# A change to a kernel

A Trainium2 kernel in raw Bass. Each change is traced through the code before it is run; then its result is given, and at the end why.

## The inputs

From the reference program:

~~~python
kernel_name = 'mk_gps_d4_gnn_r8_b511d7'
~~~

The reference program's inputs, by name, type and shape:

~~~text
x: float32 [512, 768]
src: int32 [8704]
dst: int32 [8704]
edge_attr_256: float32 [8704, 256]
edge_type_3: int32 [8704]
edge_type_4: int32 [8704]
L0_gnn_Wn: float32 [768, 768]
L0_gnn_bn: float32 [768]
L0_gnn_We: float32 [768, 256]
L0_gnn_be: float32 [768]
L0_gnn_W1: float32 [3, 768, 1536]
L0_gnn_b1: float32 [3, 768]
L0_gnn_ln_g: float32 [3, 768]
L0_gnn_ln_b: float32 [3, 768]
L0_gnn_W2: float32 [3, 768, 768]
L0_gnn_b2: float32 [3, 768]
L0_gnn_Wqkv: float32 [2304, 768]
L0_gnn_bqkv: float32 [2304]
L0_gnn_Wo: float32 [768, 768]
L0_gnn_bo: float32 [768]
L0_mix_qkv_w: float32 [2304, 768]
L0_mix_qkv_b: float32 [2304]
L0_mix_proj_w: float32 [768, 768]
L0_mix_proj_b: float32 [768]
L0_mix_rf: float32 [256, 96]
L0_ffn_Ws: float32 [768, 8]
L0_ffn_bs: float32 [8]
L0_ffn_W1: float32 [8, 768, 384]
L0_ffn_b1: float32 [8, 384]
L0_ffn_W2: float32 [8, 384, 768]
L0_ffn_b2: float32 [8, 768]
L1_gnn_W1: float32 [3, 768, 768]
L1_gnn_q1: float32 [768, 4]
L1_gnn_k1: float32 [768, 4]
L1_gnn_b1: float32 [768]
L1_gnn_W2: float32 [3, 768, 768]
L1_gnn_q2: float32 [768, 1]
L1_gnn_k2: float32 [768, 1]
L1_gnn_b2: float32 [768]
L1_mix_W_qkv: float32 [768, 2304]
L1_mix_W_proj: float32 [768, 768]
L1_mix_b_proj: float32 [768]
L1_mix_gamma: float32 [768]
L1_mix_beta: float32 [768]
L1_mix_random_features: float32 [256, 64]
L1_ffn_in_weight: float32 [384, 768]
L1_ffn_in_bias: float32 [384]
L1_ffn_out_weight: float32 [384, 768]
L2_gnn_W1: float32 [4, 768, 768]
L2_gnn_root1: float32 [768, 768]
L2_gnn_b1: float32 [768]
L2_gnn_W2: float32 [4, 768, 768]
L2_gnn_root2: float32 [768, 768]
L2_gnn_b2: float32 [768]
L2_gnn_W3: float32 [4, 768, 768]
L2_gnn_root3: float32 [768, 768]
L2_gnn_b3: float32 [768]
L2_mix_w_qkv: float32 [768, 2304]
L2_mix_w_proj: float32 [768, 768]
L2_mix_b_proj: float32 [768]
L2_ffn_Wg: float32 [768, 8]
L2_ffn_W1: float32 [8, 768, 384]
L2_ffn_b1: float32 [8, 384]
L2_ffn_W2: float32 [8, 384, 768]
L2_ffn_b2: float32 [8, 768]
L3_gnn_W_fc: float32 [64, 64]
L3_gnn_attn_l: float32 [12, 64]
L3_gnn_attn_r: float32 [12, 64]
L3_gnn_W_res: float32 [64, 64]
L3_mix_w_qkv: float32 [768, 2304]
L3_mix_w_proj: float32 [768, 768]
L3_mix_b_proj: float32 [768]
L3_ffn_gate_weight: float32 [16, 768]
L3_ffn_Wg: float32 [16, 3072, 768]
L3_ffn_Wu: float32 [16, 3072, 768]
L3_ffn_Wd: float32 [16, 768, 3072]
L3_ffn_Ws_g: float32 [1536, 768]
L3_ffn_Ws_u: float32 [1536, 768]
L3_ffn_Ws_d: float32 [768, 1536]
~~~

## The kernel

This version passes the check below. Parts that the changes do not touch are left out, as marked.

~~~python
import numpy as np
import concourse.bass as bass
from concourse import mybir
from contextlib import ExitStack, contextmanager
N, D, P = 512, 768, 128
E, EC = 8704, 8704 // 128
KC, NT = D // P, N // P
H8, D8 = 8, 96
M_RF = 256
SLOT, RING = 1024, 6
NB = 4
ME, MF = 8, 384
# ... lines 13 to 15 left out
MOE_AT = {"moe0": 122, "moe2": 353}
MOE_BIAS = {"moe0": "L0_ffn_b1", "moe2": "L2_ffn_b1"}
MOE_TILES = 6 * ME
# ... lines 19 to 22 left out
NPAIR = NE // 2
FB, FC = FX // 512, FX // P
XSLOT, XRING = KC * 512, 6
SHARED = 1536
SHARED_UP, SHARED_DOWN, SRING = 425, 449, 8
UNITS, SHARED_FIRST = 18, 16
DOWN = [[0, 1], [2], [3, 4], [5], [6, 7], [8], [9, 10], [11]]
REL3, REL4 = 3, 4
NEVER = -1e30
PACK, GROUPS = 5120, [(0, EC // 2), (EC // 2, EC)]
FEAT_PARTS = [(0, 8), (8, 24), (24, 44), (44, EC)]
BATCHES = EC // 4
PACKED = [(0, 1), (2, 3), (0, 1)]
SHIFT = EC // 2 * P // 2
# ... lines 37 to 42 stand in the diff
        ("L0_mix_bv", D, P), ("L0_mix_proj_b", D, P), ("L0_ffn_b1", ME * MF, P), ("L1_gnn_b1", D, P),
        ("L1_gnn_b2", D, P), ("L1_mix_b_proj", D, P), ("L1_mix_gamma", D, P), ("L1_mix_beta", D, P),
# ... lines 45 to 50 left out
    at, out = 0, {}
# ... lines 52 to 55 left out
class Tally:
    around = None
    def __init__(self, sem, known):
        self.sem, self.known, self.found = sem, dict(known), known
        self.n, self.loop, self.final = 0, None, bool(known)
    def tick(self, label=None):
        self.n += 1
        if label is not None:
            self.found[label] = (self.n, self.loop[0] if self.loop else None)
        return 1
    def now(self, ahead=0):
        if not self.loop:
            return self.n + ahead
        name, it = self.loop
        return it * self.known.get(("step", name), 1) + (self.n + ahead)
    def at(self, label, back=0):
        n, name = self.known[label] if self.final else (1, None)
        if name is None:
            return n
        step, times = self.known[("step", name)], self.known[("times", name)]
        if Tally.around and Tally.around[0] == name:
            return Tally.around[1] * step + (n - back * step)
        return n + (times - 1) * step
def program(nc, io, tables):
    f32, bf16, f16, i32 = mybir.dt.float32, mybir.dt.bfloat16, mybir.dt.float16, mybir.dt.int32
    ALU, ACT, AX = mybir.AluOpType, mybir.ActivationFunctionType, mybir.AxisListType
    ctx = ExitStack()
    with ctx:
        def sb(name, shape, dt=f32):
            return ctx.enter_context(nc.sbuf_tensor(name, list(shape), dt))
        def sem(name):
            return ctx.enter_context(nc.semaphore(name))
# ... lines 88 to 94 stand in the diff
            if c is None:
                return v.rearrange("p (a b) -> p a b", a=a)
            return v.rearrange("p (a b c) -> p a b c", a=a, b=b)
        def chunks(kb, n=KC):
            return area(kb, n, N)
        def tokens(kb):
            return area(kb, NT, D)
        def heads96(kb):
            return area(kb, H8, N, rows=D8)
        cnt = [area(CNT + 8 * r, NT, N) for r in range(4)]
        XT, XN = chunks(XT_), chunks(XN_)
        ring = area(WR_, RING, SLOT)
        qk = [area(QK_, 4, N), area(T_, 4, N)]
        sq, centred = chunks(T_), chunks(T_ + 12)
        iota_i = area(QK_ + 2, 1, N)[:, 0, :].bitcast(i32)
        iota_h = area(QK_ + 7, 1, N // 2)[:, 0, :].bitcast(f16)
# ... lines 111 to 119 stand in the diff
        fresh = [area(B_, NT, N), area(B_ + 8, NT, N), area(B_ + 16, NT, N), area(T_ + 8, NT, N)]
        late_sum, late_high = area(E_, NT, N), area(E_ + 8, NT, N)
        first_sum, first_high = [fresh[0], fresh[2], cnt[0]], [fresh[1], fresh[3], area(T_, NT, N)]
        probs, probs_t = area(T_, NT, N), area(T_ + 8, NT, N)
# ... lines 124 to 156 left out
        x_rows = tokens(T_)
# ... lines 158 to 164 left out
        rf0 = sb("rf0", (P, M_RF))
        small = {name: rf0[0:D8, :] if name == "rf0" else sb(name, shape) for name, shape in SMALL}
        logit_w = {heads: sb(f"logit_w{heads}", (P, 2, KC) if heads == 1 else (P, KC, 2 * heads)) for _, _, heads in LOGITS}
        ident, ones = sb("ident", [P, P]), sb("ones", [P, P])
# ... lines 169 to 175 stand in the diff
        down8 = sb("down8", [P, ME])
        key_of = sb("key_of", [96, 24], bf16)
        stat = sb("stat", [P, 256])
        comb, gate_exp, by_expert = (sb(n, [P, NT, ME]) for n in ("comb", "gate_exp", "by_expert"))
# ... lines 180 to 190 left out
        bank = [ctx.enter_context(nc.psum_tensor(f"bank{i}", [P, 512], f32)) for i in range(8)]
        tally = {n: Tally(sem(n), tables.setdefault(n, {})) for n in
                 ("bank_full", "bank_free", "tile_free", "x_tile_free", "agg_done", "act_done", "dve_done", "pool_done")}
        bank_full, bank_free, tile_free, x_tile_free, agg_done, act_done, dve_done, pool_done = (tally[n] for n in tally)
# ... lines 195 to 198 left out
        feat_in = [sem(f"feat_in{i}") for i in range(4)]
        onehot_ready, onehot_used = sem("onehot_ready"), sem("onehot_used")
        spilled = [sem(f"spilled{r}") for r in range(REL4 + 1)]
        moe_w_in = [sem(f"moe_w_in{i}") for i in range(6)]
        moe_b_in, packed = [sem(f"moe_b_in{i}") for i in range(3)], [sem("packed0"), sem("packed1")]
# ... lines 204 to 210 stand in the diff
        moe_bias_parts = nc.dram_tensor("moe_bias_parts", (2, ME, 3, BIAS), bf16, kind="Internal").ap()
        moe_up = nc.dram_tensor("moe_up", (2, ME, P, KC * MF), f32, kind="Internal").ap()
        moe_down = nc.dram_tensor("moe_down", (2, ME, P, KC * MF), f32, kind="Internal").ap()
        reloaded, out_done = [sem("reloaded4"), sem("reloaded1")], sem("out_done")
        def col(name, i, rows=P):
            at = cols_at[name] + i
# ... lines 217 to 222 stand in the diff
            with eng.Fori(0, times) as it:
                for t in mine:
# ... lines 225 to 227 left out
            for t, start in zip(mine, starts):
                step = t.n - start
# ... lines 230 to 257 left out
        PIECES = [[(3 * h // 2, slice(0, P)), (3 * h // 2 + 1, slice(0, 64))] if h % 2 == 0 else
                  [(3 * h // 2, slice(64, P)), (3 * h // 2 + 1, slice(0, P))] for h in range(4)]
        RGAT1, RGAT2, GAT = ("rgat1", 4, 3), ("rgat2", 1, 3), ("gat", 12, 1)
        block = ctx.enter_context(nc.Block())
        @block.sync
# ... lines 263 to 269 stand in the diff
                layer, at = divmod(n - 2 * KC, 3 * KC + 2)
                if n >= 2 * KC and layer < 3:
# ... lines 272 to 275 left out
            def weight_loads(start, stop, skipped):
                for n in range(max(start, RING), stop):
                    sp.wait_ge(tile_free.sem, n - RING + 1)
# ... lines 279 to 304 left out
                        sp.wait_ge(bank_full.sem, bank_full.at((tag, "rows", KC - 1)))
# ... lines 306 to 314 left out
            first, second, last = MOE_AT["moe0"], MOE_AT["moe2"] - MOE_TILES, SHARED_UP - 2 * MOE_TILES
# ... lines 316 to 330 left out
        def _(pool):
# ... lines 332 to 352 left out
            nc.gpsimd.affine_select(out=ident[:, :], in_=ident[:, :], compare_op=ALU.not_equal, fill=1.0,
                                                   base=0, pattern=[[-1, P]], channel_multiplier=1).then_inc(
# ... lines 355 to 364 left out
            nc.gpsimd.affine_select(out=before_me[:, :], in_=before_me[:, :], compare_op=ALU.is_gt, fill=0.0,
                                    base=0, pattern=[[1, P]], channel_multiplier=-1).then_inc(
# ... lines 367 to 372 left out
            for by_dst, by_src, heads in LOGITS:
                for j, name in enumerate((by_dst, by_src)):
                    if heads == 1:
                        pool.dma_start(logit_w[1][:, j, :], io[name].rearrange("p k a -> p (k a)")).then_inc(small_in, 16)
                    else:
                        pool.dma_start(logit_w[heads][:, :, j * heads:(j + 1) * heads], io[name]).then_inc(small_in, 16)
            pool.wait_ge(small_in, 16 * (len(SMALL) + 2 * len(LOGITS)))
            pool.wait_ge(pool_done.sem, pool_done.at("before_me"))
            nc.gpsimd.memset(rf0[D8:P, :], -0.5 / 32).then_inc(pool_done.sem, pool_done.tick("rf0_rows"))
            pool.wait_ge(pool_done.sem, pool_done.at("rf0_rows"))
            nc.gpsimd.memset(small["rf1"][64:128, 0, :], -0.5).then_inc(pool_done.sem, pool_done.tick("rf1_upper"))
# ... lines 384 to 397 stand in the diff
            def moe(tag):
                nth = 1 + (tag == "moe2")
                pool.wait_ge(dve_done.sem, dve_done.at((tag, "slots")))
                pool.wait_ge(bank_free.sem, bank_free.at((tag, "rows", KC - 1)))
# ... lines 402 to 437 left out
            nc.gpsimd.memset(v_ones0[:, :, :, D8:P], 1.0).then_inc(pool_done.sem, pool_done.tick("ones0"))
            moe("moe0")
            pool.wait_ge(dve_done.sem, dve_done.at(("moe0_x", KC - 1)))
            nc.gpsimd.memset(v_ones1[:, :, :, 64:P], 1.0).then_inc(pool_done.sem, pool_done.tick("ones1"))
# ... lines 442 to 447 stand in the diff
            pool.wait_ge(dve_done.sem, dve_done.at(("xy", KC - 1)))
            for n, (c, kind) in enumerate(shared_tiles):
# ... lines 450 to 452 left out
                to = shared_ring[:, n % SRING, :]
                if kind < 2:
                    pool.dma_start(to, io["weights"][SHARED_UP + 2 * c + kind, :, 0:D]).then_inc(shared_in[n % SRING], 16)
# ... lines 456 to 460 left out
        def _(pe):
# ... lines 462 to 471 left out
            def open_bank():
                if bank_full.loop or bank_full.n >= NB:
                    pe.wait_ge(bank_free.sem, bank_full.now(1 - NB))
                return bank[bank_full.n % NB]
            def group(out, pairs, last=True):
                pairs = list(pairs)
                for n, (lhsT, rhs) in enumerate(pairs):
                    end = n == len(pairs) - 1
                    ins = mm(out, lhsT, rhs, n == 0, end, last and end)
                return ins
# ... lines 482 to 486 left out
                    value = it * (16 * (tile_free.known.get(("step", name), RING) // RING)) + value
# ... lines 488 to 495 left out
            def linear(label, n_out, tiles, moving, ready=None, width=P, extra=None, squares_of=None):
                total = sum(n for n, _ in tiles) + (extra is not None)
                for m in range(n_out):
                    out = open_bank()[0:width, :]
                    k = 0
                    for n, rows in tiles:
                        slot = take_tile()
                        for j in range(n):
                            if m == 0 and ready:
                                ready(k)
                            k += 1
                            ins = mm(out, ring[0:rows, slot, j * width:(j + 1) * width], moving(k - 1),
                                     k == 1, k == total, k == total)
                        if k < total - (extra is not None):
                            state["pending"] = tile_free
                    if extra is not None:
                        ins = mm(out, ring[0:ME, slot, KC * P:KC * P + P], extra, False, True, True)
                    state["pending"] = tile_free
                    ins.then_inc(bank_full.sem, bank_full.tick((label, m)))
                    if m == 1 and squares_of:
                        pe.wait_ge(dve_done.sem, dve_done.at((squares_of, "sq_part")))
                        mm(bank[6][:, :], ones[:, :], mean[:, :], last=True).then_inc(
                            agg_done.sem, agg_done.tick((squares_of, "var")))
# ... lines 519 to 544 left out
                    pe.wait_ge(dve_done.sem, dve_done.at((label, "part")))
# ... lines 546 to 568 left out
            def aggregate(label, node_rows, counts):
                for m in range(KC):
                    out = open_bank()
                    ins = group(out[:, :], [(node_rows[:, t, m * P:(m + 1) * P], counts[:, t, :]) for t in range(NT)])
                    ins.then_inc(bank_full.sem, bank_full.tick((label, m)))
            x_n = lambda k: XN[:, k, :]
            of = lambda source: (lambda k: source[:, k, :])
            WHOLE, BY96 = [(KC, P)], [(H8, D8)]
            pe.wait_ge(x_in, 16)
            pe.wait_ge(pool_done.sem, pool_done.at("consts"))
            for n in range(BATCHES):
# ... lines 580 to 589 stand in the diff
                elif n == 10:
                    square_sums("ln0")
            for p in range(len(PACKED)):
                for g, (start, stop) in enumerate(GROUPS):
                    n = len(GROUPS) * p + g
                    banks = bank[:4] if n % 2 == 0 else bank[4:]
                    if n >= 2:
                        pe.wait_ge(act_done.sem, act_done.at(("group", n - 2)))
# ... lines 598 to 611 left out
            pe.wait_ge(act_done.sem, act_done.at(("group", len(GROUPS) * len(PACKED) - 2)))
# ... lines 613 to 621 left out
                ins.then_inc(bank_full.sem, bank_full.tick(("degree", r)))
# ... lines 623 to 667 left out
            def performer96():
# ... lines 669 to 678 left out
                for h in range(H8):
# ... lines 680 to 687 left out
                    for j in range(2):
                        out = open_bank()
                        for t in (2 * j, 2 * j + 1):
                            node = slice(t * P, (t + 1) * P)
# ... lines 692 to 722 left out
                    ins.then_inc(bank_full.sem, bank_full.tick((tag, "rows", n)))
# ... lines 724 to 814 left out
            def performer64():
# ... lines 816 to 818 left out
                for p in range(KC):
# ... lines 820 to 824 left out
                    for s in range(2):
# ... lines 826 to 829 left out
                        for j in range(2):
                            out = open_bank()
                            for t in (2 * j, 2 * j + 1):
                                node = slice(t * P, (t + 1) * P)
# ... lines 834 to 937 left out
            def elu_attention():
# ... lines 939 to 941 left out
                for p in range(KC):
# ... lines 943 to 962 left out
                    for j in range(2):
                        out = open_bank()
                        mm(out[:, :], kv_diag[:, j, :], own[:, 0, :], last=True).then_inc(
# ... lines 966 to 972 stand in the diff
                for m in range(KC):
                    out = open_bank()
                    for t in range(NT):
                        ins = mm(out[:, t * P:(t + 1) * P], XN[:, m, t * P:(t + 1) * P], None, last=t == NT - 1, transpose=True)
# ... lines 977 to 985 stand in the diff
                pe.wait_ge(bank_free.sem, bank_free.at(("nodes0", k)))
            pe.wait_ge(dve_done.sem, dve_done.at("counts_looped"))
            for n in range(3):
                tok, agg, hidden, relu = (("%s_%d" % (name, n)) for name in ("tok0", "agg0", "h0", "relu0"))
# ... lines 990 to 992 left out
                linear(hidden, KC, WHOLE * 2, lambda k: (chunks(A_) if k < KC else chunks(C_))[:, k % KC, :],
                       lambda k: pe.wait_ge(dve_done.sem, dve_done.at((agg + "_sum", k - KC))) if k >= KC else None)
# ... lines 995 to 1002 left out
            rgat(RGAT2, of(rgat1_out), WHOLE, lambda k: pe.wait_ge(dve_done.sem, dve_done.at(("rgat1", "elu", k))))
            norm_sums("ln3", XT, after(dve_done, "rgat2_x"))
            linear("f1_up", MF // P, WHOLE, of(centred), lambda k: pe.wait_ge(dve_done.sem, dve_done.at(("ln3", "d", k))), squares_of="ln3")
# ... lines 1006 to 1012 stand in the diff
            rgcn_layer("rgcnb", lambda m: pe.wait_ge(dve_done.sem, dve_done.at((("rgcn", "x"), m))))
            experts_of_one("moe2", "ln5", "routb_x", small["L2_Ws"], None)
            def graph_attention():
                ft_t, ft_rows = chunks(B_), tokens(A_)
# ... lines 1017 to 1041 left out
                    ins.then_inc(bank_full.sem, bank_full.tick((tag, "agg", m)))
# ... lines 1043 to 1199 left out
        def _(act):
            ev_reader = [None, None]
            def filled():
                return bank[bank_free.n % NB]
            def linear(label, n_out, dst, func=ACT.Identity, bias=None, width=P, scale=1.0, before=None):
                for m in range(n_out):
                    act.wait_ge(bank_full.sem, bank_free.now(1))
                    src = filled()
                    if before:
                        before(m)
                    how = {} if bias is None else {"bias": bias(m)}
                    nc.scalar.activation(dst(m), src[0:width, :], func, scale=scale, **how).then_inc(
                            bank_free.sem, bank_free.tick((label, m)))
# ... lines 1213 to 1226 left out
            def to_tokens(label, dst):
                flat = dst.rearrange("p t f -> p (t f)")
# ... lines 1229 to 1232 left out
            def norm(label, values):
# ... lines 1234 to 1242 left out
            def of(dst):
                return lambda m: dst[:, m, :]
# ... lines 1245 to 1248 left out
            for g, (start, stop) in enumerate(FEAT_PARTS):
                act.dma_start(feats[:, start:stop, :], io["feats"][:, start:stop, :]).then_inc(feat_in[g], 16)
            act.wait_ge(cols_in, 16)
            act.wait_ge(pool_done.sem, pool_done.at("consts"))
            nc.scalar.activation(warm_col[:, :], eps_col[:, :], ACT.Sqrt).then_inc(act_done.sem, act_done.tick())
            def first_bits(n):
                if n in [start // 4 for start, _ in FEAT_PARTS]:
                    act.wait_ge(feat_in[[start // 4 for start, _ in FEAT_PARTS].index(n)], 16)
                if n >= 3:
# ... lines 1258 to 1270 stand in the diff
                        nc.scalar.activation(sq[:, k, :], XN[:, k, :], ACT.Square).then_inc(act_done.sem, act_done.tick(("ln0", "sq", k)))
                elif n == 12:
                    act.wait_ge(agg_done.sem, agg_done.at(("ln0", "var")))
                    nc.scalar.activation(rstd[:, :], bank[6][:, :], ACT.Sqrt, scale=1.0 / D, bias=eps_col[:, :]).then_inc(
                        act_done.sem, act_done.tick(("ln0", "std")))
            act.wait_ge(onehot_used, EC)
# ... lines 1277 to 1285 left out
                    act.wait_ge(dve_done.sem, dve_done.at(("unpacked", p - 1)))
                for c in range(NT):
                    nc.scalar.activation(high[:, c, :], banks[c][:, :], ACT.Identity, scale=1.0 / PACK, bias=round_col[:, :]).then_inc(
                        act_done.sem, act_done.tick(("rounded", n)))
                    nc.scalar.activation(total[:, c, :], banks[c][:, :], ACT.Identity, bias=shift_col[:, :]).then_inc(
                        act_done.sem, act_done.tick(("group", n)))
                act.wait_ge(act_done.sem, act_done.at(("rounded", n)))
# ... lines 1293 to 1298 left out
            for c in range(NT):
                act.wait_ge(bank_full.sem, bank_free.now(1))
                nc.scalar.activation(cnt[2][:, c, :], filled()[:, :], ACT.Identity).then_inc(
# ... lines 1302 to 1314 stand in the diff
                def queries_and_keys(h):
                    for j, (name, b) in enumerate((("aq", "L0_gnn_bq"), ("ak", "L0_gnn_bk"))):
# ... lines 1317 to 1335 left out
            def performer96():
# ... lines 1337 to 1349 left out
                for m in range(KC):
                    act.wait_ge(bank_full.sem, bank_free.now(1))
                    src = filled()[:, :].rearrange("p (t f) -> p t f", t=NT)
                    first, split = m * P // D8, D8 - m * P % D8
# ... lines 1354 to 1389 left out
            def experts_of_one(tag, ln, func):
                def rows(n):
                    flat = moe_rows.rearrange("p t f -> p (t f)")
                    act.wait_ge(bank_full.sem, bank_free.now(1))
                    nc.scalar.activation(flat[:, n * 4 * P:(n + 1) * 4 * P], filled()[:, :], ACT.Identity).then_inc(
                        bank_free.sem, bank_free.tick((tag, "rows", n)))
# ... lines 1396 to 1564 left out
            def elu_attention():
# ... lines 1566 to 1575 left out
                for p in range(KC):
# ... lines 1577 to 1591 left out
                    nc.scalar.activation(chunks(A_)[:, p, :], filled()[:, :], ACT.Identity).then_inc(
# ... lines 1593 to 1595 left out
                    ev_free(p % 2, ("e_att", p))
                    nc.scalar.activation(EV[:, p % 2, :], src[:, :], ACT.Identity).then_inc(
# ... lines 1598 to 1610 stand in the diff
            linear("edge_part", KC, of(chunks(D_)))
            for done in spilled:
# ... lines 1613 to 1667 left out
                        bank_free.sem, bank_free.tick((tag, "agg", m)))
# ... lines 1669 to 1790 left out
        def _(dve):
# ... lines 1792 to 1796 left out
                        dve_done.sem, dve_done.tick((label, "part")))
            def norm(label, src, dst):
# ... lines 1799 to 1820 left out
                v.reciprocal(rstd[:, :], rstd[:, :]).then_inc(dve_done.sem, dve_done.tick((label, "rstd")))
                dve.wait_ge(dve_done.sem, dve_done.at((label, "rstd")))
# ... lines 1823 to 1843 left out
            def edge_kinds():
                for p, (first, second) in enumerate(PACKED):
# ... lines 1846 to 1848 left out
                    v.tensor_scalar(edge_f[:, 5, :], kinds, float(first), None, ALU.is_equal).then_inc(dve_done.sem, dve_done.tick())
# ... lines 1850 to 1853 left out
            def key(n, c):
                if isinstance(c, int):
                    return edge_f[:, n, c:c + 1]
                return edge_f[:, n, bass.ds(c, 1)]
# ... lines 1858 to 1873 stand in the diff
                    add_up("ln0", XT, n + 1)
                elif n == 5:
                    edge_kinds()
                elif n in (6, 7, 8):
                    dve.wait_ge(agg_done.sem, agg_done.at(("ln0", "sum")))
                    for k in (2 * n - 12, 2 * n - 11):
                        v.scalar_tensor_tensor(XN[:, k, :], bank[7][:, :], -1.0 / D, XT[:, k, :], ALU.mult, ALU.add).then_inc(
# ... lines 1881 to 1892 left out
            def unpacked(p, step):
# ... lines 1894 to 1901 left out
                    v.tensor_tensor(low, low, late_sum, ALU.add).then_inc(dve_done.sem, dve_done.tick(("unpacked", p)))
            def all_counts(p, step):
                low, high = fresh[2 * p], fresh[2 * p + 1]
                dve.wait_ge(dve_done.sem, dve_done.at(("unpacked", p)))
# ... lines 1906 to 1912 left out
            for p in range(len(PACKED)):
                a, b_ = (0, 1) if p < 2 else (1, 0)
                for c in range(EC):
# ... lines 1916 to 1918 left out
                    v.tensor_scalar(onehot_b[:, done % AHEAD, :], iota_h, key(b_, c), key(2 + p, c),
                                    ALU.is_equal, ALU.mult).then_inc(onehot_ready, 1)
# ... lines 1921 to 1924 left out
                    if c == 56:
                        low_part(first_sum[p], first_high[p], 2 * p)
# ... lines 1927 to 1942 stand in the diff
                own = slice(c * P, (c + 1) * P)
                v.tensor_tensor(EV[:, 0, own], ident[:, :], EV[:, 1, own], ALU.mult).then_inc(dve_done.sem, dve_done.tick())
            dve.wait_ge(dve_done.sem, dve_done.now())
            for c in range(NT):
                own = slice(c * P, (c + 1) * P)
                v.tensor_tensor(cnt[3][:, c, own], cnt[3][:, c, own], EV[:, 0, own], ALU.add).then_inc(
# ... lines 1949 to 1997 left out
            def experts_of_one(tag, ln):
# ... lines 1999 to 2004 left out
                first, rank, over, slot = (stat[:, a:a + NT] for a in (16, 20, 24, 28))
# ... lines 2006 to 2084 left out
                for p in range(SETS):
# ... lines 2086 to 2090 left out
                    for half in range(2):
                        dve.wait_ge(agg_done.sem, agg_done.at((tag, "down", p) if half else (tag, "down0", p)))
                        part = slice(half * MF, half * MF + MF)
# ... lines 2094 to 2140 left out
            def edge_weights(tag, h, relations, eps_add, at):
# ... lines 2142 to 2146 left out
                op, by = (ALU.add, 1e-16) if eps_add else (ALU.max, 1e-30)
# ... lines 2148 to 2168 left out
            def split_keys(tag, heads, r):
                rows = 2 * heads
                own, first, middle = qkrow[0:rows, r, :], key_bits[0:rows, r, :], key_middle[0:rows, :]
# ... lines 2172 to 2219 left out
            def elu_attention():
# ... lines 2221 to 2231 left out
                for p in range(KC):
                    if p + 1 < KC:
# ... lines 2234 to 2239 stand in the diff
                v.tensor_scalar(stat[0:D8, 32 + 8 * j:40 + 8 * j], cols[0:D8, at:at + H8], float(D8) ** -0.5, None, ALU.mult).then_inc(
                        dve_done.sem, dve_done.tick("scaled_bias"))
# ... lines 2242 to 2246 left out
            for n in range(3):
                for m in range(KC):
# ... lines 2249 to 2254 stand in the diff
                norm("lnh_%d" % n, chunks(B_), chunks(B_))
                for m in range(KC):
                    dve.wait_ge(bank_free.sem, bank_free.at(("w2_%d" % n, m)))
                    v.tensor_tensor(chunks(A_)[:, m, :], chunks(A_)[:, m, :], chunks(C_)[:, m, :], ALU.add).then_inc(
# ... lines 2259 to 2273 left out
            for m in range(KC):
# ... lines 2275 to 2277 left out
                v.scalar_tensor_tensor(XT[:, m, :], EV[:, m % 2, :], col("L1_gnn_b2", m), XT[:, m, :], ALU.add, ALU.add).then_inc(
# ... lines 2279 to 2282 left out
            times_rstd("f1_up_x", chunks(A_), MF // P, "f1_up")
            residual("f1", before="ln4")
            centre("ln4", True)
# ... lines 2286 to 2295 stand in the diff
                tag, heads, relations = GAT
                def joined(m):
                    x = chunks(D_)[:, m, :]
                    dve.wait_ge(bank_free.sem, bank_free.at((tag, "z", m)))
                    v.tensor_tensor(x, x, EV[:, m % 2, :], ALU.mult).then_inc(dve_done.sem, dve_done.tick())
                    dve.wait_ge(dve_done.sem, dve_done.now())
                    v.tensor_tensor(x, x, chunks(C_)[:, m, :], ALU.add).then_inc(dve_done.sem, dve_done.tick())
# ... lines 2303 to 2430 left out
    return np.concatenate(per, axis=1).reshape(-1, P, SLOT)
# ... lines 2432 to 2480 left out
def expert_tiles(a):
    flat = np.empty((NPAIR, 36, P, XSLOT), np.float32)
# ... lines 2483 to 2492 left out
    own = {"L0_gnn_bq": bq[0], "L0_gnn_bk": bq[1], "L0_gnn_bv": bq[2], "L0_mix_bq": mq[0], "L0_mix_bk": mq[1],
           "L0_mix_bv": mq[2], "L2_gnn_b": np.concatenate([a["L2_gnn_b" + l] for l in "123"])}
# ... lines 2495 to 2510 left out
def kernel(**inputs):
# ... lines 2512 to 2530 left out
    for _ in range(2):
        nc = bacc.Bacc("TRN2", target_bir_lowering=False, num_devices=1)
        io = {k: nc.dram_tensor("in_" + k, v.shape, mybir.dt.from_np(v.dtype), kind="ExternalInput").ap()
              for k, v in arrays.items()}
        io["scratch"] = nc.dram_tensor("scratch", (REL4 + 1, P, NT, N), mybir.dt.float32, kind="Internal").ap()
        io["out"] = nc.dram_tensor("out", (P, KC, N), mybir.dt.float32, kind="ExternalOutput").ap()
# ... lines 2537 to 2541 left out
~~~

## The check

Each version is built for the chip and then run in the instruction-level simulator with its race detector on. The run must end, and the outputs must be finite and agree with the reference within bounds. A version can fail by a data race, a semaphore race, a deadlock, NaN or inf, wrong values, a read of memory that it has not written, or a refusal by the build. The simulator fills memory that was never written with NaN and refuses most reads of bytes that still belong to an earlier tile.

## Change 1, to the kernel above

~~~diff
--- before.py
+++ after.py
@@ -37,6 +37,7 @@
 AHEAD = 12
 FILL = 5
 ROUND = 1.5 * 2 ** 23
+EXACT = 4096.0
 COLS = [("L0_gnn_bn", D, P), ("L0_gnn_be", D, P), ("L0_gnn_b1", 3 * D, P), ("L0_gnn_ln_g", 3 * D, P),
         ("L0_gnn_ln_b", 3 * D, P), ("L0_gnn_b2", 3 * D, P), ("L0_gnn_bq", D, D8), ("L0_gnn_bk", D, D8),
         ("L0_gnn_bv", D, P), ("L0_gnn_bo", D, P), ("L0_mix_bq", D, D8), ("L0_mix_bk", D, D8),
@@ -88,7 +89,11 @@
         KB = 256
         CNT, A_, B_, C_, D_, XN_, T_, QK_, PQ_, XT_, WR_, E_, F_, END = (
             0, 32, 44, 56, 68, 80, 92, 108, 116, 124, 136, 160, 172, 184)
+        mem_at = -(-nc.sbuf_base // 32) * 32
         mem = sb("mem", [P, END * KB])
+        f32r = mybir.dt.float32r
+        def rounded(name, kb, shape, rows=P):
+            return nc.alloc_sbuf_tensor_at(name, [rows] + list(shape), f32r, offset=mem_at + int(kb * 1024))
         def area(kb, a, b, c=None, rows=P):
             size = a * b * (c or 1)
             v = mem[0:rows, int(kb * KB):int(kb * KB) + size]
@@ -111,9 +116,8 @@
         edge_i = area(QK_ + 4, 4, EC).bitcast(i32)
         edge_f = area(QK_ + 5.25, 6, EC)
         feats = area(CNT, EC, 256)
-        feat_hot = area(E_, 8, N // 2).bitcast(bf16)
-        feat_bits = [area(kb, 3, 2 * 256).bitcast(bf16) for kb in (E_ + 8, D_, D_ + 6)]
-        feat_rest = [area(kb, 4, 256) for kb in (F_ + 8, T_ + 12)]
+        feat_hot = rounded("feat_hot", WR_, (8, N))
+        feat_bits = [rounded(f"feat_bits{n}", kb, (2, 4 * 256)) for n, kb in enumerate((WR_ + 16, E_, D_))]
         onehot_a = area(CNT + 12, AHEAD, N // 2).bitcast(bf16)
         onehot_b = area(A_, AHEAD, N // 2).bitcast(bf16)
         edge_sum_t = area(PQ_ + 4, 2, N)
@@ -169,7 +173,14 @@
         EV = sb("EV", [P, 2, N])
         mean, rstd = sb("mean", [P, N]), sb("rstd", [P, N])
         diag = [buf[:, :].rearrange("p (t d) -> p t d", t=NT) for buf in (mean, rstd)]
-        degree = [EV[:, 0, :], mean[:, :], rstd[:, :], area(F_ + 8, 1, N)[:, 0, :]]
+        inverse_degree, late_inverse = area(QK_ + 4, REL4, N), area(F_, REL4, N)
+        count_bits = [rounded(f"count_bits{r}", CNT + 8 * r, (NT, N)) for r in range(REL4)]
+        row_bits = [rounded("row_first", T_, (NT, D)), rounded("row_rest", E_, (NT, D))]
+        large_i, large_code, large_mark = area(T_ + 12, 1, NT * N)[:, 0, :].bitcast(i32), area(E_, 1, NT * N)[:, 0, :], area(T_ + 12, 1, NT * N)[:, 0, :]
+        place_of_large = sb("place_of_large", [P, 8, 2])
+        large_at = sb("large_at", [P, 3, 2], i32)
+        large_count, large_inverse = sb("large_count", [P, 2, REL4]), sb("large_inverse", [P, 2, REL4])
+        large_bits = rounded("large_bits", QK_, (2, REL4))
         eps_col, shift_col, round_col, unround_col, warm_col = (
             sb(n, [P, 1]) for n in ("eps_col", "shift_col", "round_col", "unround_col", "warm_col"))
         one_row, shift_row, shift_high_row = sb("one_row", [1, P], bf16), sb("shift_row", [1, N], bf16), sb("shift_high_row", [1, N], bf16)
@@ -204,7 +215,9 @@
         rows_out, slots_in = sem("rows_out"), [sem(f"slots_in{i}") for i in range(3)]
         y_out, y_last, y_in = [sem("y_out0"), sem("y_out1")], sem("y_last"), [sem(f"y_in{t}") for t in range(NT)]
         zeros_out, bias_out = sem("zeros_out"), sem("bias_out")
+        inverse_out, inverse_in, large_in = sem("inverse_out"), sem("inverse_in"), sem("large_in")
         bias_whole_in, bias_parts_out = sem("bias_whole_in"), sem("bias_parts_out")
+        inverse_rows = nc.dram_tensor("inverse_rows", (1, REL4 * N), f32, kind="Internal").ap()
         by_slot = nc.dram_tensor("by_slot", (SETS * P, D), f32, kind="Internal").ap()
         y_by_slot = nc.dram_tensor("y_by_slot", (BLOCKS * BLOCK, D), f32, kind="Internal").ap()
         moe_bias = nc.dram_tensor("moe_bias", (2, ME, BIAS), f32, kind="Internal").ap()
@@ -217,6 +230,8 @@
             if isinstance(i, int):
                 return cols[0:rows, at:at + 1]
             return cols[0:rows, bass.ds(at, 1)]
+        def bank_at(label):
+            return bank[(bank_free.known.get(label, (1, None))[0] - 1) % NB]
         @contextmanager
         def loop(eng, name, times, mine):
             starts = [t.n for t in mine]
@@ -263,7 +278,7 @@
         def _(sp):
             sp.dma_start(XT, io["xT"]).then_inc(x_in, 16)
             sp.dma_start(cols[:, :], io["cols"]).then_inc(cols_in, 16)
-            sp.wait_ge(feat_in[1], 16)
+            sp.wait_ge(onehot_used, EC)
             for s in range(RING):
                 sp.dma_start(ring[:, s, :], io["weights"][s]).then_inc(w_in[s], 16)
             def place_of(n):
@@ -384,14 +399,67 @@
             pool.wait_ge(pool_done.sem, pool_done.at("rf1_upper"))
             nc.gpsimd.memset(small["rf1"][0:64, 1, :], -0.5).then_inc(pool_done.sem, pool_done.tick("norm_rows"))
             pool.wait_ge(pool_done.sem, pool_done.at("norm_rows"))
+            def step(op, *args):
+                op(*args).then_inc(pool_done.sem, pool_done.tick())
+                pool.wait_ge(pool_done.sem, pool_done.now())
+            def large_counts():
+                scalars, tensors, at = nc.gpsimd.tensor_scalar, nc.gpsimd.tensor_tensor, place_of_large
+                beyond = float(P * NT * N + 1)
+                nc.gpsimd.iota(large_i, pattern=[[1, NT * N]], base=1, channel_multiplier=NT * N).then_inc(pool_done.sem, pool_done.tick())
+                pool.wait_ge(pool_done.sem, pool_done.now())
+                step(nc.gpsimd.tensor_copy, large_code, large_i)
+                step(scalars, large_mark, cnt[2].rearrange("p t n -> p (t n)"), EXACT, None, ALU.is_gt)
+                step(tensors, large_code, large_mark, large_code, ALU.mult)
+                step(scalars, large_mark, large_mark, beyond, None, ALU.mult)
+                tensors(large_mark, large_mark, large_code, ALU.subtract).then_inc(pool_done.sem, pool_done.tick("large_marks"))
+                pool.wait_ge(dve_done.sem, dve_done.at("large_top"))
+                step(nc.gpsimd.partition_all_reduce, at[:, 1, :], at[:, 0, :], P, bass.bass_isa.ReduceOp.max)
+                step(scalars, at[:, 2, 0:1], at[:, 1, 0:1], -1.0, 0.0, ALU.add, ALU.max)
+                step(scalars, at[:, 0, 1:2], at[:, 1, 1:2], -1.0, beyond - 1.0, ALU.mult, ALU.add)
+                step(scalars, at[:, 0, 0:1], at[:, 1, 1:2], 0.0, None, ALU.is_gt)
+                step(tensors, at[:, 2, 1:2], at[:, 0, 0:1], at[:, 0, 1:2], ALU.mult)
+                def whole_part(to, of, size):
+                    step(scalars, at[:, to, :], at[:, of, :], 1.0 / size, -(size - 1) / 2 / size, ALU.mult, ALU.add)
+                    step(scalars, at[:, to, :], at[:, to, :], ROUND, None, ALU.add)
+                    step(scalars, at[:, to, :], at[:, to, :], -ROUND, None, ALU.add)
+                def combine(to, a, by, b):
+                    step(scalars, at[:, 7, :], at[:, a, :], by, None, ALU.mult)
+                    step(tensors, at[:, to, :], at[:, 7, :], at[:, b, :], ALU.add)
+                whole_part(3, 2, N)
+                combine(4, 3, -float(N), 2)
+                whole_part(5, 3, NT)
+                combine(6, 5, -float(NT), 3)
+                combine(5, 6, float(P), 5)
+                whole_part(6, 4, P)
+                combine(6, 6, float(N - P * NT * N), 5)
+                combine(6, 4, float(NT * N), 6)
+                for n in range(3):
+                    step(nc.gpsimd.tensor_copy, large_at[:, n, :], at[:, 4 + n, :])
+                for e in range(2):
+                    flat = pool.value_load(large_at[0:1, 2, e:e + 1], min_val=0, max_val=P * NT * N - 1)
+                    pool.dma_start(large_mark[0:1, REL4 * e:REL4 * e + REL4], io["scratch"][0:REL4].rearrange("r p t n -> (p t n) r")[bass.ds(flat, 1), :],
+                                   allow_slow_non_contiguous=True).then_inc(large_in, 16)
+                pool.wait_ge(dve_done.sem, dve_done.at("inverse_degree"))
+                pool.dma_start(inverse_rows, inverse_degree[0:1, :, :].rearrange("p r n -> p (r n)")).then_inc(inverse_out, 16)
+                for e in range(2):
+                    node = pool.value_load(large_at[0:1, 1, e:e + 1], min_val=0, max_val=N - 1)
+                    step(nc.gpsimd.tensor_copy, large_inverse[:, e, :], inverse_degree[:, :, bass.ds(node, 1)].rearrange("p r a -> p (r a)"))
+                step(tensors, at[:, 7, 0:1], at[:, 2, 0:1], at[:, 2, 1:2], ALU.subtract)
+                step(scalars, at[:, 7, 0:1], at[:, 7, 0:1], 1.0, None, ALU.min)
+                step(tensors, large_inverse[:, 1, :], large_inverse[:, 1, :], at[:, 7, 0:1].to_broadcast([P, REL4]), ALU.mult)
+                pool.wait_ge(large_in, 32)
+                pool.wait_ge(inverse_out, 16)
+                nc.gpsimd.partition_broadcast(large_count[:, :, :].rearrange("p e r -> p (e r)"), large_mark[0:1, 0:2 * REL4], P).then_inc(pool_done.sem, pool_done.tick("large"))
+                pool.wait_ge(pool_done.sem, pool_done.at("large"))
             for r in range(REL4):
-                pool.wait_ge(dve_done.sem, dve_done.at(("norm", r)))
+                pool.wait_ge(dve_done.sem, dve_done.at(("unpacked", r // 2)))
                 pool.dma_start(io["scratch"][r], fresh[r]).then_inc(spilled[r], 16)
             pool.wait_ge(bank_free.sem, bank_free.at(("count_t", NT - 1)))
             pool.dma_start(io["scratch"][REL4], cnt[2]).then_inc(spilled[REL4], 16)
             for done in spilled:
                 pool.wait_ge(done, 16)
             pool.wait_ge(dve_done.sem, dve_done.at(("unpacked", 2)))
+            large_counts()
             nc.gpsimd.tensor_tensor(cnt[2], cnt[2], cnt[0], ALU.subtract).then_inc(pool_done.sem, pool_done.tick("count_rest"))
             pool.wait_ge(pool_done.sem, pool_done.at("count_rest"))
             nc.gpsimd.tensor_tensor(cnt[2], cnt[2], cnt[1], ALU.subtract).then_inc(pool_done.sem, pool_done.tick("counts"))
@@ -442,6 +510,7 @@
             pool.wait_ge(dve_done.sem, dve_done.at("rgat2_last"))
             for r in range(REL4):
                 pool.dma_start(cnt[r], io["scratch"][r]).then_inc(reloaded[0], 16)
+            pool.dma_start(late_inverse.rearrange("p r n -> p (r n)"), inverse_rows.to_broadcast([P, REL4 * N])).then_inc(inverse_in, 16)
             pool.wait_ge(dve_done.sem, dve_done.at(("routb_x", KC - 1)))
             pool.dma_start(cnt[0], io["scratch"][REL4]).then_inc(reloaded[1], 16)
             moe("moe2")
@@ -580,10 +649,10 @@
                 pe.wait_ge(onehot_ready, 4 * n + 4)
                 for b in range(4):
                     for f in range(2):
-                        for part in range(3):
+                        for part in range(2):
                             at = b * 256 + f * P
                             ins = nc.tensor.matmul(bank[4 + f][:, :], feat_bits[n % 3][:, part, at:at + P], feat_hot[:, n % 2 * 4 + b, :],
-                                                   start=n == 0 and b == 0 and part == 0, stop=n == BATCHES - 1 and b == 3 and part == 2)
+                                                   start=n == 0 and b == 0 and part == 0, stop=n == BATCHES - 1 and b == 3 and part == 1)
                     ins.then_inc(onehot_used, 1)
                 if n == 5:
                     norm_sums("ln0", XT, lambda k: None)
@@ -966,7 +1035,6 @@
                                 bank_full.sem, bank_full.tick(("e_out", p, j)))
                 linear("proj2", KC, WHOLE, of(chunks(A_)), after(dve_done, "e_att"))
             def rgcn_layer(tag, ready):
-                x_rows = tokens(T_)
                 g = [chunks(a) for a in (A_, B_, C_, D_)]
                 for m in range(KC):
                     ready(m)
@@ -977,9 +1045,12 @@
                     ins.then_inc(bank_full.sem, bank_full.tick(((tag, "tok"), m)))
                 all_of(bank_free, (tag, "tok"))
                 for r in range(REL4):
-                    aggregate((tag, "agg", r), x_rows, cnt[r])
+                    for m in range(KC):
+                        out = open_bank()
+                        ins = group(out[:, :], [(rows[:, t, m * P:(m + 1) * P], count_bits[r][:, t, :]) for rows in row_bits for t in range(NT)])
+                        ins.then_inc(bank_full.sem, bank_full.tick(((tag, "agg", r), m)))
                 linear((tag, "out"), KC, WHOLE * 5, lambda k: XN[:, k, :] if k < KC else g[k // KC - 1][:, k % KC, :],
-                       lambda k: pe.wait_ge(bank_free.sem, bank_free.at(((tag, "agg", k // KC - 1), k % KC))) if k >= KC else None)
+                       lambda k: pe.wait_ge(dve_done.sem, dve_done.at(((tag, "agg_x"), k // KC - 1))) if k >= KC and k % KC == 0 else None)
             linear("nodes0", KC, WHOLE, x_n, after(dve_done, "ln0"))
             linear("edge_part", KC, [(2, P)], of(edge_sum_t), lambda k: pe.wait_ge(act_done.sem, act_done.at(("edge_sum_t", k))))
             for k in range(KC):
@@ -1006,7 +1077,7 @@
             linear("f1_down", KC, [(3, P)], of(chunks(A_)), after(act_done, "f1_hidden"))
             norm_sums("ln4", XT, after(dve_done, "f1_x"))
             elu_attention()
-            pe.wait_ge(reloaded[0], 16 * REL4)
+            pe.wait_ge(dve_done.sem, dve_done.at("count_bits"))
             with loop(pe, "rgcn", 2, (bank_full, tile_free)):
                 rgcn_layer("rgcn", lambda m: pe.wait_ge(dve_done.sem, dve_done.at((("rgcn", "x"), m), 1)))
             state["tile"] += 5 * KC
@@ -1258,13 +1329,8 @@
                     act.wait_ge(onehot_used, 4 * (n - 2))
                 nc.scalar.activation(feat_bits[n % 3][:, 0, :], feats[:, 4 * n:4 * n + 4, :].rearrange("p a f -> p (a f)"),
                                      ACT.Identity).then_inc(act_done.sem, act_done.tick(("first_bits", n)))
-            first_bits(0)
             for n in range(BATCHES):
-                act.wait_ge(dve_done.sem, dve_done.at(("feat_rest", n)))
-                nc.scalar.activation(feat_bits[n % 3][:, 1, :], feat_rest[n % 2].rearrange("p a f -> p (a f)"), ACT.Identity).then_inc(
-                    act_done.sem, act_done.tick(("middle_bits", n)))
-                if n + 1 < BATCHES:
-                    first_bits(n + 1)
+                first_bits(n)
                 if n in (7, 8, 9):
                     for k in (2 * n - 14, 2 * n - 13):
                         act.wait_ge(dve_done.sem, dve_done.at(("ln0", "d", k)))
@@ -1302,13 +1368,14 @@
                         bank_free.sem, bank_free.tick(("count_t", c)))
             for r in range(REL4):
                 act.wait_ge(bank_full.sem, bank_free.now(1))
-                nc.scalar.activation(degree[r], filled()[:, :], ACT.Identity).then_inc(
+                nc.scalar.activation(inverse_degree[:, r, :], filled()[:, :], ACT.Identity).then_inc(
                         bank_free.sem, bank_free.tick(("degree", r)))
             act.wait_ge(bank_full.sem, bank_free.now(1))
             nc.scalar.activation(bias_rows[:, :], filled()[0:3 * ME, 0:2 * P], ACT.Identity).then_inc(
                 bank_free.sem, bank_free.tick("moe_bias"))
             packed_counts(len(PACKED) - 1, 1)
             def softmax_attention():
+                act.wait_ge(pool_done.sem, pool_done.at("large"))
                 linear("v0", KC, of(chunks(C_)), bias=bias_of("L0_gnn_bv"))
                 to_tokens("v0_tok", tokens(B_))
                 s = float(D8) ** -0.5
@@ -1598,13 +1665,14 @@
                             bank_free.sem, bank_free.tick(("e_out", p, 1)))
                 residual("proj2", bias_of("L2_mix_b_proj"))
             def rgcn_layer(tag, layer):
-                put_tok = tokens(T_)
                 for m in range(KC):
                     act.wait_ge(bank_full.sem, bank_free.now(1))
-                    nc.scalar.activation(put_tok[:, :, m * P:(m + 1) * P], filled()[:, :].rearrange("p (t f) -> p t f", t=NT), ACT.Identity).then_inc(
-                            bank_free.sem, bank_free.tick(((tag, "tok"), m)))
+                    nc.scalar.activation(row_bits[0][:, :, m * P:(m + 1) * P], filled()[:, :].rearrange("p (t f) -> p t f", t=NT), ACT.Identity).then_inc(
+                            act_done.sem, act_done.tick(((tag, "first"), m)))
+                    bank_free.tick(((tag, "tok"), m))
                 for r in range(REL4):
-                    linear((tag, "agg", r), KC, of(chunks((A_, B_, C_, D_)[r])))
+                    for m in range(KC):
+                        bank_free.tick(((tag, "agg", r), m))
                 if layer is not None:
                     linear((tag, "out"), KC, of(chunks(T_)), ACT.Relu, lambda m: col("L2_gnn_b", layer * KC + m))
             linear("nodes0", KC, of(chunks(A_)), bias=bias_of("L0_gnn_bn"))
@@ -1858,16 +1926,13 @@
             def flat(x):
                 return x.rearrange("p a f -> p (a f)")
             for n in range(BATCHES):
-                bits, rest = feat_bits[n % 3], flat(feat_rest[n % 2])
-                dve.wait_ge(act_done.sem, act_done.at(("first_bits", n)))
-                v.tensor_tensor(rest, flat(feats[:, 4 * n:4 * n + 4, :]), bits[:, 0, :], ALU.subtract).then_inc(
-                    dve_done.sem, dve_done.tick(("feat_rest", n)))
+                bits = feat_bits[n % 3]
                 if n >= 2:
                     dve.wait_ge(onehot_used, 4 * (n - 1))
                 for b in range(4):
                     v.tensor_scalar(feat_hot[:, n % 2 * 4 + b, :], iota_h, key(1, 4 * n + b), None, ALU.is_equal)
-                dve.wait_ge(act_done.sem, act_done.at(("middle_bits", n)))
-                v.tensor_tensor(bits[:, 2, :], rest, bits[:, 1, :], ALU.subtract).then_inc(onehot_ready, 4)
+                dve.wait_ge(act_done.sem, act_done.at(("first_bits", n)))
+                v.tensor_tensor(bits[:, 1, :], flat(feats[:, 4 * n:4 * n + 4, :]), bits[:, 0, :], ALU.subtract).then_inc(onehot_ready, 4)
                 if n == 0:
                     dve.wait_ge(x_in, 16)
                 if n < 4:
@@ -1927,16 +1992,10 @@
             for r in range(REL4):
                 dve.wait_ge(bank_free.sem, bank_free.at(("degree", r)))
                 if r == 0:
-                    v.tensor_copy(EV[:, 1, :], degree[r]).then_inc(dve_done.sem, dve_done.tick())
+                    v.tensor_copy(EV[:, 1, :], inverse_degree[:, r, :]).then_inc(dve_done.sem, dve_done.tick())
                 else:
-                    v.tensor_tensor(EV[:, 1, :], EV[:, 1, :], degree[r], ALU.add).then_inc(dve_done.sem, dve_done.tick())
-                dve.wait_ge(dve_done.sem, dve_done.now())
-                v.tensor_scalar(degree[r], degree[r], 1.0, None, ALU.max).then_inc(dve_done.sem, dve_done.tick())
-                dve.wait_ge(dve_done.sem, dve_done.now())
-                v.reciprocal(degree[r], degree[r]).then_inc(dve_done.sem, dve_done.tick())
-                dve.wait_ge(dve_done.sem, dve_done.now())
-                v.tensor_tensor(fresh[r], fresh[r], degree[r].rearrange("p (a n) -> p a n", a=1).to_broadcast([P, NT, N]), ALU.mult).then_inc(
-                    dve_done.sem, dve_done.tick(("norm", r)))
+                    v.tensor_tensor(EV[:, 1, :], EV[:, 1, :], inverse_degree[:, r, :], ALU.add).then_inc(dve_done.sem, dve_done.tick())
+                dve.wait_ge(dve_done.sem, dve_done.now())
             dve.wait_ge(dve_done.sem, dve_done.now())
             dve.wait_ge(bank_free.sem, bank_free.at(("count_t", NT - 1)))
             for c in range(NT):
@@ -2234,6 +2293,10 @@
                         queries_and_keys(p + 1)
                     dve.wait_ge(bank_free.sem, bank_free.at(("e_out", p, 1)))
                     divide(chunks(A_)[:, p, :], EV[:, p % 2, :], ("e_att", p))
+                    if p == 0:
+                        dve.wait_ge(reloaded[0], 16 * REL4)
+                    if p < REL4:
+                        v.tensor_copy(count_bits[p][:, :, :], cnt[p]).then_inc(dve_done.sem, dve_done.tick("count_bits"))
                 residual("proj2")
             for j, name in enumerate(("L0_mix_bq", "L0_mix_bk")):
                 at = cols_at[name]
@@ -2249,6 +2312,13 @@
                     dve.wait_ge(bank_free.sem, bank_free.at(("agg0_%d" % n, m)))
                     v.tensor_tensor(chunks(C_)[:, m, :], chunks(C_)[:, m, :], chunks(D_)[:, m, :], ALU.add).then_inc(
                             dve_done.sem, dve_done.tick(("agg0_%d_sum" % n, m)))
+                if n == 0:
+                    v.tensor_scalar(inverse_degree, inverse_degree, 1.0, None, ALU.max).then_inc(dve_done.sem, dve_done.tick())
+                    dve.wait_ge(dve_done.sem, dve_done.now())
+                    v.reciprocal(inverse_degree, inverse_degree).then_inc(dve_done.sem, dve_done.tick("inverse_degree"))
+                    dve.wait_ge(pool_done.sem, pool_done.at("large_marks"))
+                    for e, marks in enumerate((large_code, large_mark)):
+                        v.reduce_max(place_of_large[:, 0, e:e + 1], marks, axis=AX.X).then_inc(dve_done.sem, dve_done.tick("large_top"))
                 for m in range(KC - 1):
                     dve.wait_ge(bank_free.sem, bank_free.at(("h0_%d" % n, m)))
                     add_up("lnh_%d" % n, chunks(B_), m)
@@ -2286,10 +2356,38 @@
             normalised("ln4")
             times_rstd("v4_x", chunks(D_), KC, "v4")
             elu_attention()
+            dve.wait_ge(pool_done.sem, pool_done.at("large"))
+            v.tensor_copy(large_bits[:, :, :], large_count[:, :, :]).then_inc(dve_done.sem, dve_done.tick())
+            dve.wait_ge(dve_done.sem, dve_done.now())
+            v.tensor_tensor(large_count[:, :, :], large_count[:, :, :], large_bits[:, :, :], ALU.subtract).then_inc(dve_done.sem, dve_done.tick())
+            dve.wait_ge(dve_done.sem, dve_done.now())
+            v.tensor_tensor(large_count[:, :, :], large_count[:, :, :], large_inverse[:, :, :], ALU.mult).then_inc(dve_done.sem, dve_done.tick())
+            dve.wait_ge(dve_done.sem, dve_done.now())
+            dve.wait_ge(inverse_in, 16)
+            large_from, large_to = ([dve.value_load(large_at[0:1, n, e:e + 1], min_val=0, max_val=N - 1) for e in range(2)] for n in range(2))
+            def aggregates(tag):
+                for m in range(KC):
+                    own = slice(m * P, (m + 1) * P)
+                    dve.wait_ge(act_done.sem, act_done.at(((tag, "first"), m)))
+                    v.tensor_tensor(row_bits[1][:, :, own], bank_at(((tag, "tok"), m))[:, :].rearrange("p (t f) -> p t f", t=NT),
+                                    row_bits[0][:, :, own], ALU.subtract).then_inc(bank_free.sem, 1)
+                for r in range(REL4):
+                    whole = chunks((A_, B_, C_, D_)[r])
+                    for m in range(KC):
+                        dve.wait_ge(bank_full.sem, bank_full.at(((tag, "agg", r), m)))
+                        v.tensor_tensor(whole[:, m, :], bank_at(((tag, "agg", r), m))[:, :], late_inverse[:, r, :], ALU.mult).then_inc(bank_free.sem, 1)
+                    dve.wait_ge(bank_free.sem, bank_free.at(((tag, "agg", r), KC - 1)))
+                    for e in range(2):
+                        to, of = whole[:, :, bass.ds(large_to[e], 1)], XN[:, :, bass.ds(large_from[e], 1)]
+                        v.scalar_tensor_tensor(to, of, large_count[:, e, r:r + 1], to, ALU.mult, ALU.add).then_inc(
+                            dve_done.sem, dve_done.tick(((tag, "agg_x"), r)))
+                        dve.wait_ge(dve_done.sem, dve_done.now())
             with loop(dve, "rgcn", 2, (dve_done,)):
+                aggregates("rgcn")
                 dve.wait_ge(bank_free.sem, bank_free.at((("rgcn", "out"), KC - 1)))
                 for m in range(KC):
                     v.tensor_copy(XN[:, m, :], chunks(T_)[:, m, :]).then_inc(dve_done.sem, dve_done.tick((("rgcn", "x"), m)))
+            aggregates("rgcnb")
             residual("routb", before="ln5")
             experts_of_one("moe2", "ln5")
             def graph_attention():
~~~

### Trace

1. Hunks in order.
   - Adds `EXACT`, `mem_at`, and `rounded(...)`, which gives float32r tensors at fixed offsets inside `mem`.
   - `feat_hot` moves to WR_, and `feat_bits` goes to WR_+16, E_ and D_ with two parts.
   - `degree` becomes `inverse_degree` (QK_+4) and `late_inverse` (F_). `count_bits`, `row_bits` and the `large_*` buffers are new.
   - New semaphores `inverse_out`, `inverse_in`, `large_in`; a DRAM row; `bank_at`.
   - SP waits `onehot_used` >= EC before loading the ring.
   - Pool gains `large_counts()`, earlier spills and a late DMA.
   - PE has two feature parts, an rgcn aggregation over two row parts, and new waits.
   - ACT loses the middle part, evacuates degrees to `inverse_degree`, waits for "large", and ticks `bank_free` without incrementing in rgcn.
   - DVE loses the normalisation of `fresh` and gains the reciprocal, maxima, `count_bits` and `aggregates`.

2. Placement of the feature phase, in KiB of `mem`. `feat_hot` is 8*512*4 = 16: 136..152. Each `feat_bits` is 2*1024*4 = 8: 152..160, 160..168, 68..76. `feats` is 68*1 KiB: 0..68. No overlap. The ring at 136..160 is loaded after `sp.wait_ge(onehot_used, EC)`. PE increments 4 times per batch, and 17*4 = 68 = EC, so the last matmul is done. Nothing in the 17 batches uses a weight tile, so no cycle forms.

3. Rotation of the feature phase. `first_bits(n)` for n=3 waits `onehot_used` 4, which is batch 0; for n=16 it waits 56, batches 0..13, and slot 16%3 = 1 was last used by batch 13. `feat_hot` at n=2 waits 4 and at n=16 waits 60. DVE waits `("first_bits", n)` before part 1, then increments by 4. PE stops at `part == 1`. Could ACT's new order block ln0? ACT n=7 waits d0 and d1, which DVE makes at n=6; ACT n=12 waits the variance, which PE makes after batch 10. Both are earlier, so this closes.

4. `inverse_degree` covers 112..120, over `edge_f` and `iota_h`; `edge_sum_t` starts at 120. Can ACT write it while DVE still makes one-hots? The degree matmuls come in PE order after all three packed passes, each of which waits for its one-hots. ACT waits `bank_full`. The reads of `edge_f` are over.

5. Spills now wait `("unpacked", r // 2)`. That label's last tick is the final add on `low`, and `all_counts` waits for the same label. The normalised values are no longer wanted in scratch, as the inverse is applied after aggregation. `for done in spilled` on ACT still protects B_.

6. `large_i`/`large_mark` cover 104..112, over `fresh[3]` (100..108). Could PE still read `fresh[3]` for its degree? Pool first waits `("unpacked", 2)`. That depends on the last `packed_counts`, which ACT issues after it evacuates the degrees. `large_code` at E_ overlies `late_sum`, whose last read is the add that ticks that label. Closed.

7. Index arithmetic. i = p*2048+t*512+n. `whole_part(3,2,N)` computes i/512 - 511/1024, rounded: fractions 0 and 511/512 both round to the floor. Row 4 becomes n and row 5 becomes t*128+p. Row 6 is n*2048 + (n//128)*(512-262144) + row 5; with n = 128c+q that is q*2048+c*512+row, the transposed place in scratch. All values are below 2^24, so fp32 is exact. `large_from` is n (source) and `large_to` is the destination, matching `inverse_degree[:, :, ds(node)]`. If nothing exceeds 4096 both indices are 0 and the residual is 0; if both marks coincide, min(0,1) zeroes the second.

8. Waiting in `large_counts`. Pool waits "large_top", made by DVE in GNN pass 0 after `agg0_0_sum`; DVE there waits "large_marks", made before Pool waits. So those two do not cross. Pool's `"counts"` now comes after "large_top". If PE needed it for pass 0, a cycle would form. The printed PE wait before the passes is `counts_looped`, a DVE label whose printed producer lines wait only for degrees and `count_t`. The lines 990 to 992 are left out, so any wait there is not visible. cnt[2] holds the remainder kind.

9. Reads of the large buffers. Both DMAs into `large_mark` are covered by `wait_ge(large_in, 32)`, the full total of both, as the DMA page of the Trainium skill requires. They start after DVE's two maxima (the last "large_top" tick). `inverse_out` is waited for before the late DMA reads `inverse_rows`. ACT waits "large" before softmax writes QK_. DVE waits "large" before `value_load`. GPSIMD steps are each followed by a wait, which covers the cross-core hazard in the Trainium skill's GPSIMD reference.

10. `count_bits[r]` occupies cnt[r] exactly. The copy is in place with equal start, after `reloaded[0]` 64. p runs 0..3 of 6, so all four are made; PE waits the last "count_bits" tick.

11. `bank_free` now has two incrementers. Is there a moment when both can count? In tok, ACT increments only `act_done` and DVE increments `bank_free` after it. Earlier ACT increments precede "first" on ACT. ACT's next `bank_free` increment is for "out", whose group needs PE's wait on `agg_x` r=3, after all 30 DVE increments. The owners never overlap.

12. Banks: one rgcn trip is 6+24+6 = 36 groups, a multiple of 4, so `bank_at` with the first trip's number holds in trip 2. DVE reads a tok bank only after ACT's read, and PE reopens it only after DVE's increment. No same-bank collision.

13. Tick arithmetic with `back`=1. The step grew from 6 to 14, and x_m is at start+8+m+1; minus 14 gives start+m-5, as before. Three ticks were inserted before the loop, so trip 0 waits for later ticks than formerly: stronger, never weaker. Those ticks need only "large", so no cycle. In trip 1 the wait is start+9+m, x_m of trip 0.

14. `aggregates` data. `row_bits` at T_ (92..104) and E_ (160..172) are read after `all_of(bank_free, tok)`. The rank-one fix waits `bank_free` for the last agg, then `dve_done.now()` between e=0 and 1, so the same column is safe. XN is rewritten only after "out". PE's `agg_x` wait at k%KC == 0 covers the whole r.

15. E_ and F_ (172..180) in the late phase: the SP and ring lines that could prefetch into them for moe2 are left out. The printed positions (`MOE_AT["moe2"] - MOE_TILES`) put that expert after all rgcn tiles, but the exact wait is unseen. The added small tensors are a few hundred bytes.

16. Weighing. No printed line yields a fault. The riskiest new access is the shared `bank_free` counting in rgcn, closed by PE's wait on `agg_x` before any "out" group ends. What remains are the unseen "counts" wait in pass 0 and the unseen users of E_/F_. The forecast is that the version passes.

Verdict before the run: it passes the check (chance of passing: 66 in 100).

### Result

The version passed the check. It also gave the right result on a Trainium2 chip.

## Why change 1 passed

A near version was refused by the build:

~~~text
ValueError: Your last dimension for scratch ap.ap=[[0, 128], [262144, 4]] isn't contiguous! This results in O(n) DMAs for 1 element each. Fix or silence with `dma_start(..., allow_slow_non_contiguous=True)` or `with nc.allow_non_contiguous_dma(reason=...)`, which add [1, 1] padding
  line 2635, in kernel: program(nc, io, tables)
  line 345, in program: @block.gpsimd
  line 462, in _: large_counts()
  line 440, in large_counts: pool.dma_start(large_count[:, e, :], io["scratch"][0:REL4].rearrange("r p t n -> (p t n) r")[bass.ds(flat, 1), :].to_broadcast([P, REL4])).then_inc(
~~~

From that version to this one:

~~~diff
--- before.py
+++ after.py
@@ -438,6 +438,6 @@
                 for e in range(2):
                     flat = pool.value_load(large_at[0:1, 2, e:e + 1], min_val=0, max_val=P * NT * N - 1)
-                    pool.dma_start(large_count[:, e, :], io["scratch"][0:REL4].rearrange("r p t n -> (p t n) r")[bass.ds(flat, 1), :].to_broadcast([P, REL4])).then_inc(
-                        large_in, 16)
+                    pool.dma_start(large_mark[0:1, REL4 * e:REL4 * e + REL4], io["scratch"][0:REL4].rearrange("r p t n -> (p t n) r")[bass.ds(flat, 1), :],
+                                   allow_slow_non_contiguous=True).then_inc(large_in, 16)
                 pool.wait_ge(dve_done.sem, dve_done.at("inverse_degree"))
                 pool.dma_start(inverse_rows, inverse_degree[0:1, :, :].rearrange("p r n -> p (r n)")).then_inc(inverse_out, 16)
@@ -450,5 +450,5 @@
                 pool.wait_ge(large_in, 32)
                 pool.wait_ge(inverse_out, 16)
-                nc.gpsimd.tensor_copy(at[:, 0, :], at[:, 2, :]).then_inc(pool_done.sem, pool_done.tick("large"))
+                nc.gpsimd.partition_broadcast(large_count[:, :, :].rearrange("p e r -> p (e r)"), large_mark[0:1, 0:2 * REL4], P).then_inc(pool_done.sem, pool_done.tick("large"))
                 pool.wait_ge(pool_done.sem, pool_done.at("large"))
             for r in range(REL4):
@@ -2297,5 +2297,5 @@
                         dve.wait_ge(reloaded[0], 16 * REL4)
                     if p < REL4:
-                        v.tensor_copy(count_bits[p], cnt[p]).then_inc(dve_done.sem, dve_done.tick("count_bits"))
+                        v.tensor_copy(count_bits[p][:, :, :], cnt[p]).then_inc(dve_done.sem, dve_done.tick("count_bits"))
                 residual("proj2")
             for j, name in enumerate(("L0_mix_bq", "L0_mix_bk")):
~~~

The easiest place to break was the fetch of the two large counts. `rearrange("r p t n -> (p t n) r")[bass.ds(flat, 1), :]` takes one element from each of four relations, so the last dimension steps 262144 elements, which is P * NT * N = 128 * 4 * 512.

The near version issued this fetch with `.to_broadcast([P, REL4])` and no flag. The build refused `[[0, 128], [262144, 4]]` because its last dimension is not contiguous. The rule comes from the message: such a DMA must be fixed or silenced with `allow_slow_non_contiguous=True` or `with nc.allow_non_contiguous_dma(reason=...)`. It is a builder check on descriptor cost. The Trainium skill's DMA page agrees that a strided last dimension costs one descriptor per element.

The passing version adds that flag and fetches four elements per entry into `large_mark[0:1, ...]`, instead of 128 * 4 = 512. The spread over partitions moves to `partition_broadcast`, after `pool.wait_ge(large_in, 32)`, the full count of both DMAs. In the near version the tick "large" hung on a plain `tensor_copy`, because the DMA itself filled `large_count`.

The shared `bank_free` count holds too: PE needs `agg_x` of r = 3 before an "out" group ends, after 6 + 24 = 30 DVE increments.

The trace in hindsight. The forecast was right. Steps 11 and 12 decided it: they close the two incrementers of `bank_free` and the bank numbers, 6 + 24 + 6 = 36 groups per trip.

The trace missed the build risk. Step 9 checked the two DMAs into `large_mark` for their semaphore total and their order after the maxima, and did not test the stride of 262144 or the flag that permits it.

Step 15 says "a few hundred bytes": the added small tensors are 64 + 24 + 32 + 32 = 152 bytes per partition.

Steps 8 and 15 rested on left-out lines: a possible PE wait on "counts" in pass 0, and the ring users of E_ and F_. The pass settles both for the simulator, and the chip run gave the right result.

To carry over. When a change adds a DMA over a rearranged DRAM tensor, work out the step of the last dimension and look for the flag or the `with nc.allow_non_contiguous_dma(reason=...)` that the builder demands when it is not contiguous, besides checking the semaphore total. When a broadcast moves from the DMA to an engine, check that it waits for the full count of every DMA that feeds it.
